# A change to a kernel

A Trainium2 kernel in raw Bass for eight cores. Each change is traced through the code before it is run; then its result is given, and at the end why.

## The inputs

From the reference program:

~~~python
kernel_name = 'mk_sandwich_d1_jaxref_2048_b9e46c'
def setup_inputs(seed: int = 0):
    np.random.seed(seed)
    _w = jnp.asarray
    def _L0_attn_setup():
        import jax, jax.numpy as jnp
        import numpy as np
        B, N, E, H = (1, 4096, 2048, 16)
        D = E // H
        DEGREE = 4
        LN_EPS = 1e-05
        ROPE_BASE = 10000.0
        def rope_cos_sin(n, d):
            inv_freq = 1.0 / ROPE_BASE ** (jnp.arange(0, d, 2, dtype=jnp.float32) / d)
            t = jnp.arange(n, dtype=jnp.float32)[:, None] * inv_freq[None, :]
            return (jnp.cos(t), jnp.sin(t))
        def apply_rope(x, cos, sin):
            x1, x2 = jnp.split(x, 2, axis=-1)
            c = cos[None, :, None, :]
            s = sin[None, :, None, :]
            return jnp.concatenate([x1 * c - x2 * s, x1 * s + x2 * c], axis=-1)
        def layernorm(x, scale, bias, eps=LN_EPS):
            m = jnp.mean(x, axis=-1, keepdims=True)
            v = jnp.var(x, axis=-1, keepdims=True)
            return (x - m) * jax.lax.rsqrt(v + eps) * scale + bias
        def polynomial_attention(q, k, v, degree, is_causal):
            a = jnp.einsum('bhnd,bhmd->bhnm', q, k) ** degree
            if is_causal:
                a = jnp.tril(a)
            denom = jnp.sum(a, axis=-1, keepdims=True)
            return jnp.einsum('bhnm,bhmd->bhnd', a / denom, v)
        key = jax.random.key(seed)
        k0, k1, k2 = jax.random.split(key, 3)
        x = jax.random.normal(k0, (B, N, E), dtype=jnp.float32)
        w_qkv = jax.random.normal(k1, (E, 3 * E), dtype=jnp.float32) * (1.0 / np.sqrt(E))
        w_out = jax.random.normal(k2, (E, E), dtype=jnp.float32) * (1.0 / np.sqrt(E))
        ln_scale = jnp.ones((D,), dtype=jnp.float32)
        ln_bias = jnp.zeros((D,), dtype=jnp.float32)
        return {'x': x, 'w_qkv': w_qkv, 'w_out': w_out, 'ln_scale': ln_scale, 'ln_bias': ln_bias}
    _L0_attn_in = _L0_attn_setup()
    def _L0_ffn_setup():
        import jax, jax.numpy as jnp
        import numpy as np
        def binarize_weight(w):
            alpha = jnp.mean(jnp.abs(w), axis=tuple(range(1, w.ndim)), keepdims=True)
            bw = jnp.where(w >= 0, 1.0, -1.0) * alpha
            return jax.lax.stop_gradient(bw - w) + w
        key = jax.random.key(seed)
        k1, k2, k3 = jax.random.split(key, 3)
        in_features, out_features = (2048, 2048)
        x = jax.random.normal(k1, (8, 2048, in_features), dtype=jnp.float32)
        std = np.sqrt(2.0 / out_features).astype(np.float32)
        weight = jax.random.normal(k2, (out_features, in_features), dtype=jnp.float32) * std
        bias = jax.random.normal(k3, (out_features,), dtype=jnp.float32) * 0.01
        return {'x': x, 'weight': weight, 'bias': bias}
    _L0_ffn_in = _L0_ffn_setup()
    _d = {
        "L0_attn_x": _L0_attn_in["x"],
        "L0_attn_w_qkv": _L0_attn_in["w_qkv"],
        "L0_attn_w_out": _L0_attn_in["w_out"],
        "L0_attn_ln_scale": _L0_attn_in["ln_scale"],
        "L0_attn_ln_bias": _L0_attn_in["ln_bias"],
        "L0_ffn_weight": _L0_ffn_in["weight"],
        "L0_ffn_bias": _L0_ffn_in["bias"],
    }
    _x0 = _d["L0_attn_x"]
    _d["L0_attn_x"] = jax.random.normal(jax.random.fold_in(jax.random.key(seed), 1), (8, 2048, 2048), dtype=_x0.dtype)
    del _x0
    return _d
~~~

## The kernel

This version passes the check below. Parts that the changes do not touch are left out, as marked.

~~~python
import contextlib
import numpy as np
import ml_dtypes
import concourse.bass as bass
import concourse.mybir as mybir
from concourse.ap import AP
from concourse.bass_utils import run_bass_kernel_spmd
F32 = mybir.dt.float32
BF16 = mybir.dt.bfloat16
FP8 = mybir.dt.float8e4
AOT = mybir.AluOpType
ACTF = mybir.ActivationFunctionType
AX = mybir.AxisListType
N = 2048
E = 2048
H = 16
D = 128
MC = 16
KC = 16
NB = 4
EPS = 1e-5
LAG = 4
BLAG = 2
SHIFT = 3
def host_consts():
    inv = 1.0 / (10000.0 ** (np.arange(0, D, 2, dtype=np.float32) / D))
    t = np.arange(N, dtype=np.float32)[:, None] * inv[None, :]
    cos = np.cos(t).astype(np.float32)
    sin = np.sin(t).astype(np.float32)
    return {
        "ctab": np.ascontiguousarray(
            np.concatenate([cos, cos], 1).astype(ml_dtypes.bfloat16)),
        "stab": np.ascontiguousarray(
            np.concatenate([-sin, sin], 1).astype(ml_dtypes.bfloat16)),
        "tri": np.triu(np.ones((128, 128), np.float32)).astype(ml_dtypes.bfloat16),
    }
class Seen:
    def __init__(self, eng):
        self.eng = eng
        self.top = {}
    def wait_ge(self, sem, value):
        if value > self.top.get(sem.name, 0):
            self.eng.wait_ge(sem, value)
            self.top[sem.name] = value
def unit(h, i, j):
    return h * 40 + 2 * i * (i + 1) + j
def attention_steps(h):
    for i in range(NB):
        nj = 4 * i + 4
        for j in range(nj):
            yield ("s", h, i, j)
        yield ("end", h, i, nj)
    yield ("spill", h, 0, 0)
def projection_steps(h):
    for m in range(MC):
        yield ("qkv", h, m, 0)
    yield ("stats", h, 0, 0)
    for m in range(MC):
        yield ("norm", h, m, 0)
    yield ("final", h, 0, 0)
def steps():
    yield ("wload", 0, 0, 0)
    yield ("wload", 1, 0, 0)
    for h in range(H + 1):
        uq = list(projection_steps(h)) if h < H else []
        ua = list(attention_steps(h - 1)) if h >= 1 else []
        ia = 0
        for iq, one in enumerate(uq):
            yield one
            want = int(round((iq + 1 - SHIFT) * len(ua) / max(1, len(uq) - SHIFT)))
            while ia < min(max(0, want), len(ua)):
                yield ua[ia]
                ia += 1
        while ia < len(ua):
            yield ua[ia]
            ia += 1
        if h + 2 < H:
            yield ("wload", h + 2, 0, 0)
        if h == 0:
            yield ("fwload", 0, 0, 0)
        elif h < H:
            yield ("fwsign", h - 1, 0, 0)
            yield ("fwload", h, 0, 0)
        else:
            yield ("fwsign", H - 1, 0, 0)
        if h == H - 1:
            yield ("wout", 0, 0, 0)
def build_nc():
    nc = bass.Bass("TRN2", target_bir_lowering=False)
    xh = nc.dram_tensor("xb", [N, E], F32, kind="ExternalInput")
    wqkv = nc.dram_tensor("wqkv", [E, 3 * E], F32, kind="ExternalInput")
    wout = nc.dram_tensor("wout", [E, E], F32, kind="ExternalInput")
    gam = nc.dram_tensor("gam", [D], F32, kind="ExternalInput")
    bet = nc.dram_tensor("bet", [D], F32, kind="ExternalInput")
    fwt = nc.dram_tensor("fwt", [E, E], F32, kind="ExternalInput")
    fb = nc.dram_tensor("fb", [E], F32, kind="ExternalInput")
    ctabh = nc.dram_tensor("ctab", [N, D], BF16, kind="ExternalInput")
    stabh = nc.dram_tensor("stab", [N, D], BF16, kind="ExternalInput")
    trih = nc.dram_tensor("tri", [128, 128], BF16, kind="ExternalInput")
    out_h = nc.dram_tensor("out", [N, E], F32, kind="ExternalOutput")
    attn_h = nc.dram_tensor("attn_sc", [MC, 128, H, 128], BF16, kind="Internal")
    sgn_h = nc.dram_tensor("sgn_sc", [E, E], FP8, kind="Internal")
    with contextlib.ExitStack() as top:
        TE = top.enter_context
        def sem(name):
            return TE(nc.semaphore(name))
        LNXT = TE(nc.sbuf_tensor("LNXT", [128, KC * N], BF16))
        GAM = TE(nc.sbuf_tensor("GAM", [128, 1], F32))
        BET = TE(nc.sbuf_tensor("BET", [128, 1], F32))
        CP = TE(nc.sbuf_tensor("CP", [128, 8], F32))
        ACC = TE(nc.sbuf_tensor("ACC", [128, E], F32))
        ONE = TE(nc.sbuf_tensor("ONE", [128, 128], F32))
        C_ZERO, C_I128, C_I2048, C_EPS, C_TWO, C_ONE = 0, 1, 2, 3, 4, 5
        def cp(col):
            return CP[:, col:col + 1]
        with contextlib.ExitStack() as sA:
            TA = sA.enter_context
            CT = TA(nc.sbuf_tensor("CT", [128, MC * 128], BF16))
            ST = TA(nc.sbuf_tensor("ST", [128, MC * 128], BF16))
            TRI = TA(nc.sbuf_tensor("TRI", [128, 128], BF16))
            DEN = [TA(nc.sbuf_tensor(f"DEN{i}", [128, 16], F32)) for i in range(2)]
            RINV = [TA(nc.sbuf_tensor(f"RINV{i}", [128, 16], F32)) for i in range(2)]
            OUTH = [TA(nc.sbuf_tensor(f"OUTH{i}", [128, N], BF16)) for i in range(2)]
            AFM = [TA(nc.sbuf_tensor(f"AFM{i}", [128, N], BF16)) for i in range(2)]
            XB = [TA(nc.sbuf_tensor(f"XB{i}", [128, E], F32)) for i in range(2)]
            LNC = [TA(nc.sbuf_tensor(f"LNC{i}", [128, E], BF16)) for i in range(2)]
            XS = TA(nc.sbuf_tensor("XS", [128, 8], F32))
            WH = [TA(nc.sbuf_tensor(f"WH{i}", [128, KC * 384], BF16)) for i in range(2)]
            QR = TA(nc.sbuf_tensor("QR", [128, MC * 256], F32))
            T1 = [TA(nc.sbuf_tensor(f"T1{i}", [128, 256], F32)) for i in range(2)]
            T2 = [TA(nc.sbuf_tensor(f"T2{i}", [128, 256], F32)) for i in range(2)]
            SUMS = TA(nc.sbuf_tensor("SUMS", [128, 32], F32))
            SS = TA(nc.sbuf_tensor("SS", [128, 32], F32))
            MEANS = TA(nc.sbuf_tensor("MEANS", [128, 32], F32))
            RQ = TA(nc.sbuf_tensor("RQ", [128, 32], F32))
            SMA = TA(nc.sbuf_tensor("SMA", [128, 32], F32))
            SMB = TA(nc.sbuf_tensor("SMB", [128, 32], F32))
            QN = TA(nc.sbuf_tensor("QN", [128, MC * 256], BF16))
            P4S = [TA(nc.sbuf_tensor(f"P4S{i}", [128, 128], F32)) for i in range(4)]
            QFM = [TA(nc.sbuf_tensor(f"QFM{i}", [128, N], BF16)) for i in range(2)]
            KFM = [TA(nc.sbuf_tensor(f"KFM{i}", [128, N], BF16)) for i in range(2)]
            VPAD = [TA(nc.sbuf_tensor(f"VPAD{i}", [128, MC * 129], BF16))
                    for i in range(2)]
            S4B = [TA(nc.sbuf_tensor(f"S4B{i}", [128, 512], BF16)) for i in range(6)]
            PQ = [TA(nc.psum_tensor(f"PQ{i}", [128, 512], F32)) for i in range(2)]
            PS = [TA(nc.psum_tensor(f"PS{i}", [128, 512], F32)) for i in range(4)]
            PV = [TA(nc.psum_tensor(f"PV{i}", [128, 512], F32)) for i in range(2)]
# ... lines 148 to 153 left out
        with contextlib.ExitStack() as sB:
            TB = sB.enter_context
            SW = TB(nc.sbuf_tensor("SW", [128, KC * E], FP8))
            X = [TB(nc.sbuf_tensor(f"X{i}", [128, E], F32)) for i in range(5)]
            Y = TB(nc.sbuf_tensor("Y", [128, E], F32))
            ALPHB = TB(nc.sbuf_tensor("ALPHB", [128, E], F32))
            JUNK = TB(nc.sbuf_tensor("JUNK", [128, E], BF16))
            LN2C = [TB(nc.sbuf_tensor(f"LN2C{i}", [128, E], BF16)) for i in range(2)]
            L2F = [TB(nc.sbuf_tensor(f"L2F{i}", [128, E], BF16)) for i in range(3)]
            AT = [TB(nc.sbuf_tensor(f"AT{i}", [128, H * 128], BF16)) for i in range(3)]
            BST = TB(nc.sbuf_tensor("BST", [128, 24], F32))
            OST = TB(nc.sbuf_tensor("OST", [128, 24], F32))
            BM = [TB(nc.sbuf_tensor(f"BM{i}", [128, 8], F32)) for i in range(5)]
            OM = [TB(nc.sbuf_tensor(f"OM{i}", [128, 8], F32)) for i in range(2)]
            CM = [TB(nc.sbuf_tensor(f"CM{i}", [128, 8], F32)) for i in range(2)]
            PB = TB(nc.psum_tensor("PB", [128, E], F32))
            PC = TB(nc.psum_tensor("PC", [128, E], F32))
        d_gam, d_bet, d_bias = sem("d_gam"), sem("d_bet"), sem("d_bias")
# ... lines 172 to 177 left out
        d_ct, d_st, d_tri = sem("d_ct"), sem("d_st"), sem("d_tri")
        d_x = [sem(f"d_x{i}") for i in range(2)]
        d_xt = [sem(f"d_xt{i}") for i in range(2)]
        d_w = [[sem(f"d_w{i}_{k}") for k in range(3)] for i in range(2)]
        d_qk = [sem(f"d_qk{k}") for k in range(2)]
        d_at = [sem(f"d_at{i}") for i in range(2)]
        d_as = [sem(f"d_as{i}") for i in range(2)]
        d_fw = [sem(f"d_fw{i}") for i in range(2)]
        d_fs = [sem(f"d_fs{i}") for i in range(2)]
        consts, ones = sem("consts"), sem("ones")
        xst, xsd, lnc = sem("xst"), sem("xsd"), sem("lnc")
        pq, t1s, t2s, vp, qr = sem("pq"), sem("t1s"), sem("t2s"), sem("vp"), sem("qr")
        sq, hst, hsd, qn, qf = sem("sq"), sem("hst"), sem("hsd"), sem("qn"), sem("qf")
        ps, s2, s4, tri, pvd = sem("ps"), sem("s2"), sem("s4"), sem("tri"), sem("pvd")
        den, lnd, rin, oh = sem("den"), sem("lnd"), sem("rin"), sem("oh")
# ... lines 193 to 200 left out
        def stage_a_over(w):
            w.wait_ge(pvd, 640)
            w.wait_ge(oh, 256)
            w.wait_ge(ala, 16)
            w.wait_ge(d_as[0], 128)
            w.wait_ge(d_as[1], 128)
            w.wait_ge(d_fs[0], 128)
            w.wait_ge(d_fs[1], 128)
        def row_steps():
            for c in range(MC + BLAG):
                if c < MC:
                    yield ("proj", c)
                if c >= BLAG:
                    yield ("ffn", c - BLAG)
        def ln_smalls_v(w, v, S, b0, stp, base, dev, nth, ready):
            for s, value in ready:
                w.wait_ge(s, value)
            v.tensor_scalar(S[:, b0 + 2:b0 + 3], S[:, b0:b0 + 1], cp(C_I2048), None,
                            AOT.mult, AOT.bypass).then_inc(stp, 1)
            v.tensor_scalar(S[:, b0 + 3:b0 + 4], S[:, b0 + 1:b0 + 2], cp(C_I2048), None,
                            AOT.mult, AOT.bypass).then_inc(stp, 1)
            w.wait_ge(stp, base + 1)
            v.tensor_tensor(S[:, b0 + 4:b0 + 5], S[:, b0 + 2:b0 + 3],
                            S[:, b0 + 2:b0 + 3], AOT.mult).then_inc(stp, 1)
            w.wait_ge(stp, base + 3)
            v.tensor_tensor(S[:, b0 + 4:b0 + 5], S[:, b0 + 3:b0 + 4],
                            S[:, b0 + 4:b0 + 5], AOT.subtract).then_inc(stp, 1)
            w.wait_ge(dev, nth + 1)
            v.reciprocal(S[:, b0 + 6:b0 + 7], S[:, b0 + 5:b0 + 6]).then_inc(stp, 1)
            w.wait_ge(stp, base + 5)
        def ln_root_s(w, s, S, b0, stp, base, dev):
            w.wait_ge(stp, base + 4)
            s.activation(S[:, b0 + 5:b0 + 6], S[:, b0 + 4:b0 + 5], ACTF.Sqrt,
                         bias=cp(C_EPS)).then_inc(dev, 1)
        def pv_unit_t(w, t, h, i, j):
            u = unit(h, i, j)
            par = h % 2
            r = j - 4 * i
            s0 = 128 * max(0, r)
            w.wait_ge(s4, u + 1)
            if r >= 0:
                w.wait_ge(tri, 16 * h + 4 * i + r + 1)
            w.wait_ge(vp, 16 * (h + 1))
            w.wait_ge(ones, 2)
            if j == 0:
                w.wait_ge(oh, 16 * h + 4 * i)
            for sub in range(max(0, r), 4):
                bank, off = sub // 2, 256 * (sub % 2)
                mm = t.matmul(PV[bank][:, off:off + 129],
                              S4B[u % 6][:, 128 * sub - s0:128 * sub - s0 + 128],
                              VPAD[par][:, j * 129:j * 129 + 129],
                              start=(j == 0 and sub % 2 == 0),
                              stop=(j == 4 * i + sub and sub % 2 == 1))
                if sub == 3:
                    mm.then_inc(pvd, 1)
        def tensor_program(t):
            w = Seen(t)
            for kind, h, a, b in steps():
                if kind == "qkv":
                    par, m, n = h % 2, a, h * 16 + a
                    w.wait_ge(d_xt[m % 2], 16 * (m // 2 + 1))
                    for k in range(3):
                        w.wait_ge(d_w[par][k], 16 * (h // 2 + 1))
                    w.wait_ge(vp, n - 1)
                    for kc in range(KC):
# ... lines 266 to 270 left out
                    mm.then_inc(pq, 1)
                elif kind == "s":
                    i, j = a, b
                    par, u = h % 2, unit(h, i, j)
                    s0 = 128 * max(0, j - 4 * i)
                    w.wait_ge(qf, 2 * (h + 1))
                    w.wait_ge(s2, u - 3)
                    t.matmul(PS[u % 4][:, 0:512 - s0],
# ... lines 279 to 281 left out
                    if j >= LAG:
                        pv_unit_t(w, t, h, i, j - LAG)
                elif kind == "end":
                    for j in range(max(0, b - LAG), b):
                        pv_unit_t(w, t, h, a, j)
# ... lines 287 to 317 left out
        def wc_plane(kc):
            return XB0B[:, 0:E] if kc % 2 == 0 else XB1B[:, E:2 * E]
        def bits_plane(kc):
            return XB0U[:, 0:E] if kc % 2 == 0 else XB1U[:, E:2 * E]
        def sg_plane(kc):
            return XB0E[:, 2 * E + (kc % 2) * E:2 * E + (kc % 2 + 1) * E]
        def vector_program(v):
# ... lines 325 to 335 left out
            for c in range(MC):
# ... lines 337 to 341 left out
                ln_smalls_v(w, v, XS, 0, xst, 7 * c + 2, xsd, c, [(xst, 7 * c + 2)])
                w.wait_ge(d_xt[b], 16 * (c // 2))
                v.tensor_scalar(LNC[b][:], XB[b][:], XS[:, 2:3], XS[:, 6:7],
                                AOT.subtract, AOT.mult).then_inc(lnc, 1)
            w.wait_ge(d_ct, 16)
            w.wait_ge(d_st, 16)
            w.wait_ge(d_tri, 16)
            w.wait_ge(ones, 4)
            for kind, h, a, bb in steps():
                par = h % 2
                if kind == "qkv":
# ... lines 353 to 358 left out
                    v.tensor_tensor(T2[b][:],
                                    AP(PQ[b], 64, [[512, 128], [128, 2], [-64, 2], [1, 64]]),
                                    AP(ST, m * 128, [[MC * 128, 128], [0, 2], [1, 128]]),
                                    AOT.mult).then_inc(t2s, 1)
                    w.wait_ge(pvd, 40 * (h - 1))
                    v.tensor_copy(VPAD[par][:, m * 129:m * 129 + 128],
                                  PQ[b][:, 256:384]).then_inc(vp, 1)
                    w.wait_ge(t1s, n + 1)
                    w.wait_ge(t2s, n + 1)
                    for k in range(2):
                        col = 2 * m + k
                        o = m * 256 + k * 128
                        v.scalar_tensor_tensor(
                            QR[:, o:o + 128], T1[b][:, k * 128:(k + 1) * 128], cp(C_ZERO),
                            T2[b][:, k * 128:(k + 1) * 128], AOT.add, AOT.add,
                            accum_out=SUMS[:, col:col + 1]).then_inc(qr, 1)
                elif kind == "stats":
                    w.wait_ge(qr, 32 * (h + 1))
                    v.tensor_scalar(MEANS[:], SUMS[:], cp(C_I128), None, AOT.mult,
                                    AOT.bypass).then_inc(hst, 1)
                    w.wait_ge(sq, 32 * (h + 1))
                    v.tensor_scalar(SMA[:], SS[:], cp(C_I128), None, AOT.mult,
                                    AOT.bypass).then_inc(hst, 1)
                    w.wait_ge(hst, 5 * h + 1)
                    v.tensor_tensor(SMB[:], MEANS[:], MEANS[:], AOT.mult).then_inc(hst, 1)
                    w.wait_ge(hst, 5 * h + 3)
                    v.tensor_tensor(SMA[:], SMA[:], SMB[:], AOT.subtract).then_inc(hst, 1)
                    w.wait_ge(hsd, h + 1)
                    v.reciprocal(RQ[:], SMB[:]).then_inc(hst, 1)
                elif kind == "norm":
                    m = a
                    w.wait_ge(hst, 5 * h + 5)
                    for k in range(2):
# ... lines 392 to 394 left out
                        v.tensor_scalar(
                            QN[:, k * N + m * 128:k * N + m * 128 + 128],
                            QR[:, o:o + 128], MEANS[:, col:col + 1], RQ[:, col:col + 1],
                            AOT.subtract, AOT.mult).then_inc(qn, 1)
                elif kind == "s" and bb - 4 * a >= 0:
                    u = unit(h, a, bb)
                    w.wait_ge(s4, u + 1)
                    v.tensor_tensor(S4B[u % 6][:, 0:128], S4B[u % 6][:, 0:128], TRI[:],
                                    AOT.mult).then_inc(tri, 1)
                elif kind == "end":
                    i = a
                    w.wait_ge(pvd, unit(h, i, bb - 1) + 1)
                    for sub in range(4):
                        bank, off = sub // 2, 256 * (sub % 2)
                        v.tensor_copy(DEN[par][:, i * 4 + sub:i * 4 + sub + 1],
                                      PV[bank][:, off + 128:off + 129]).then_inc(den, 1)
                    w.wait_ge(rin, 4 * h + i + 1)
                    w.wait_ge(d_at[par], 16 * (h // 2))
                    for sub in range(4):
                        blk = i * 4 + sub
                        bank, off = sub // 2, 256 * (sub % 2)
                        v.tensor_scalar(OUTH[par][:, blk * 128:(blk + 1) * 128],
                                        PV[bank][:, off:off + 128],
                                        RINV[par][:, blk:blk + 1], None,
                                        AOT.mult, AOT.bypass).then_inc(oh, 1)
                elif kind == "fwsign":
                    kc = h
# ... lines 422 to 504 left out
        def scalar_program(s):
# ... lines 506 to 509 left out
            w.wait_ge(d_gam, 16)
            w.wait_ge(d_bet, 16)
            for kind, h, a, bb in steps():
                par = h % 2
                if kind == "qkv":
                    m, n = a, h * 16 + a
                    w.wait_ge(hst, 5 * h)
                    for k in range(2):
                        col = 2 * m + k
                        o = m * 256 + k * 128
                        w.wait_ge(qr, 2 * n + k + 1)
                        w.wait_ge(sq, 2 * n + k - 3)
                        s.activation(P4S[col % 4][:], QR[:, o:o + 128], ACTF.Square,
                                     accum_out=SS[:, col:col + 1]).then_inc(sq, 1)
                elif kind == "stats":
                    w.wait_ge(hst, 5 * h + 4)
                    s.activation(SMB[:], SMA[:], ACTF.Sqrt, bias=cp(C_EPS)).then_inc(hsd, 1)
                elif kind == "final":
                    for k, fm in ((0, QFM), (1, KFM)):
                        w.wait_ge(d_qk[k], 16 * (h + 1))
                        s.activation(fm[par][:], fm[par][:], ACTF.Identity, bias=BET[:],
                                     scale=GAM[:]).then_inc(qf, 1)
                elif kind == "s":
                    i, j = a, bb
                    u = unit(h, i, j)
                    nj = 512 - 128 * max(0, j - 4 * i)
                    w.wait_ge(ps, u + 1)
                    s.activation(S2B[u % 4][:, 0:nj], PS[u % 4][:, 0:nj],
                                 ACTF.Square).then_inc(s2, 1)
                    w.wait_ge(s2, u + 1)
                    w.wait_ge(pvd, u - 5)
                    s.activation(S4B[u % 6][:, 0:nj], S2B[u % 4][:, 0:nj],
                                 ACTF.Square).then_inc(s4, 1)
                elif kind == "end":
                    i = a
                    w.wait_ge(den, 16 * h + 4 * i + 4)
                    w.wait_ge(oh, 16 * (h - 1))
                    s.activation(RINV[par][:, i * 4:i * 4 + 4], DEN[par][:, i * 4:i * 4 + 4],
                                 ACTF.Ln).then_inc(lnd, 1)
                    w.wait_ge(lnd, 4 * h + i + 1)
                    s.activation(RINV[par][:, i * 4:i * 4 + 4], RINV[par][:, i * 4:i * 4 + 4],
                                 ACTF.Exp, scale=-1.0).then_inc(rin, 1)
# ... lines 552 to 573 left out
        def gpsimd_program(g):
# ... lines 575 to 588 left out
            for kind, h, a, b in steps():
                par = h % 2
                if kind == "wload":
                    w.wait_ge(pq, 16 * (h - 1))
                    for k, off in enumerate((h * 128, E + h * 128, 2 * E + h * 128)):
                        g.dma_start(out=AP(WH[par], k * 128,
                                           [[KC * 384, 128], [384, 16], [1, 128]]),
                                    in_=AP(wqkv, off, [[3 * E, 128], [3 * E * 128, 16],
                                                       [1, 128]])).then_inc(d_w[par][k], 16)
                elif kind == "spill":
                    w.wait_ge(d_at[par], 16 * (h // 2 + 1))
                    g.dma_start(out=AP(attn_h, h * 128,
                                       [[H * 128, 128], [128 * H * 128, 16], [1, 128]]),
                                in_=AP(AFM[par], 0, [[N, 128], [128, 16], [1, 128]])
                                ).then_inc(d_as[par], 16)
# ... lines 604 to 610 left out
                elif kind == "fwsign":
# ... lines 612 to 654 left out
        def sync_program(y):
            w = Seen(y)
            for c in range(MC):
                b = c % 2
                w.wait_ge(lnc, c + 1)
                y.dma_start_transpose(
                    AP(LNXT, c * 128, [[KC * N, 128], [N, 16], [1, 128]]),
                    AP(LNC[b], 0, [[E, 128], [128, 16], [1, 128]])).then_inc(d_xt[b], 16)
# ... lines 663 to 678 left out
            stage_a_over(w)
# ... lines 680 to 688 left out
        def _(t):
            tensor_program(t)
        @block.vector
        def _(v):
            vector_program(v)
        @block.scalar
        def _(s):
            scalar_program(s)
        @block.gpsimd
        def _(g):
            gpsimd_program(g)
        @block.sync
        def _(y):
            sync_program(y)
    return nc
_CACHE = {}
# ... lines 705 to 725 left out
~~~

## The check

Each version is built for the chip and then run in the instruction-level simulator with its race detector on. The run must end, and the outputs must be finite and agree with the reference within bounds. A version can fail by a data race, a semaphore race, a deadlock, NaN or inf, wrong values, a read of memory that it has not written, or a refusal by the build. The simulator fills memory that was never written with NaN and refuses most reads of bytes that still belong to an earlier tile.

## Change 1, to the kernel above

~~~diff
--- before.py
+++ after.py
@@ -21,7 +21,6 @@
 EPS = 1e-5
 LAG = 4
 BLAG = 2
-SHIFT = 3
 def host_consts():
     inv = 1.0 / (10000.0 ** (np.arange(0, D, 2, dtype=np.float32) / D))
     t = np.arange(N, dtype=np.float32)[:, None] * inv[None, :]
@@ -44,46 +43,66 @@
             self.top[sem.name] = value
 def unit(h, i, j):
     return h * 40 + 2 * i * (i + 1) + j
+def width(i, j):
+    return 512 - 128 * max(0, j - 4 * i)
+def squared_by_vector(h, u):
+    return h >= H - 2 and u % 2 == 1
 def attention_steps(h):
-    for i in range(NB):
-        nj = 4 * i + 4
-        for j in range(nj):
-            yield ("s", h, i, j)
-        yield ("end", h, i, nj)
-    yield ("spill", h, 0, 0)
-def projection_steps(h):
-    for m in range(MC):
-        yield ("qkv", h, m, 0)
-    yield ("stats", h, 0, 0)
-    for m in range(MC):
-        yield ("norm", h, m, 0)
-    yield ("final", h, 0, 0)
+    order = [(i, j) for i in range(NB) for j in range(4 * i + 4)]
+    slot, place = [], 0
+    for k, (i, j) in enumerate(order):
+        place = max(place + (3 if j == 0 and i > 0 else 0), k + LAG)
+        slot.append(place)
+        place += 0 if j % 2 == 0 else 1
+    done = 0
+    for k in range(max(slot) + 1):
+        if k < len(order):
+            i, j = order[k]
+            yield 0.35 + 0.65 * width(i, j) / 512, ("s", h, i, j)
+        while done < len(order) and slot[done] <= k:
+            i, j = order[done]
+            yield 0.0, ("pv", h, i, j)
+            if j == 4 * i + 1 or j == 4 * i + 3:
+                yield 0.0, ("epi", h, i, (j - 4 * i) // 2)
+            done += 1
+    yield 0.0, ("spill", h, 0, 0)
 def steps():
     yield ("wload", 0, 0, 0)
     yield ("wload", 1, 0, 0)
-    for h in range(H + 1):
-        uq = list(projection_steps(h)) if h < H else []
-        ua = list(attention_steps(h - 1)) if h >= 1 else []
-        ia = 0
-        for iq, one in enumerate(uq):
-            yield one
-            want = int(round((iq + 1 - SHIFT) * len(ua) / max(1, len(uq) - SHIFT)))
-            while ia < min(max(0, want), len(ua)):
-                yield ua[ia]
-                ia += 1
+    for p in range(H + 2):
+        ua = list(attention_steps(p - 2)) if p >= 2 else []
+        total = sum(weight for weight, _ in ua)
+        done, ia, normed = 0.0, 0, 0
+        if 1 <= p <= H:
+            yield ("stats", p - 1, 0, 0)
+        for m in range(MC):
+            if 1 <= p <= H:
+                while normed < min(MC, (m + 1) * 16 / 13):
+                    yield ("norm", p - 1, normed, 0)
+                    normed += 1
+                if m == 12:
+                    yield ("final", p - 1, 0, 0)
+                if m == 15:
+                    yield ("gain", p - 1, 0, 0)
+            for q in range(4):
+                if p < H:
+                    yield ("qkv", p, m, q)
+                while ia < len(ua) and done <= total * (4 * m + q + 1) / 64:
+                    done += ua[ia][0]
+                    yield ua[ia][1]
+                    ia += 1
+            if m == 1 and 1 <= p and p + 1 < H:
+                yield ("wload", p + 1, 0, 0)
+            if m == 2 and 1 <= p <= H:
+                yield ("fwload", p - 1, 0, 0)
+            if m == 8 and 1 <= p <= H:
+                yield ("fwsign", p - 1, 0, 0)
+            if m == 14 and 1 <= p <= H:
+                yield ("fwstore", p - 1, 0, 0)
         while ia < len(ua):
-            yield ua[ia]
+            yield ua[ia][1]
             ia += 1
-        if h + 2 < H:
-            yield ("wload", h + 2, 0, 0)
-        if h == 0:
-            yield ("fwload", 0, 0, 0)
-        elif h < H:
-            yield ("fwsign", h - 1, 0, 0)
-            yield ("fwload", h, 0, 0)
-        else:
-            yield ("fwsign", H - 1, 0, 0)
-        if h == H - 1:
+        if p == H - 1:
             yield ("wout", 0, 0, 0)
 def build_nc():
     nc = bass.Bass("TRN2", target_bir_lowering=False)
@@ -118,33 +137,36 @@
             CT = TA(nc.sbuf_tensor("CT", [128, MC * 128], BF16))
             ST = TA(nc.sbuf_tensor("ST", [128, MC * 128], BF16))
             TRI = TA(nc.sbuf_tensor("TRI", [128, 128], BF16))
-            DEN = [TA(nc.sbuf_tensor(f"DEN{i}", [128, 16], F32)) for i in range(2)]
             RINV = [TA(nc.sbuf_tensor(f"RINV{i}", [128, 16], F32)) for i in range(2)]
             OUTH = [TA(nc.sbuf_tensor(f"OUTH{i}", [128, N], BF16)) for i in range(2)]
             AFM = [TA(nc.sbuf_tensor(f"AFM{i}", [128, N], BF16)) for i in range(2)]
             XB = [TA(nc.sbuf_tensor(f"XB{i}", [128, E], F32)) for i in range(2)]
-            LNC = [TA(nc.sbuf_tensor(f"LNC{i}", [128, E], BF16)) for i in range(2)]
+            LNC = TA(nc.sbuf_tensor("LNC", [128, 2 * E], BF16))
             XS = TA(nc.sbuf_tensor("XS", [128, 8], F32))
             WH = [TA(nc.sbuf_tensor(f"WH{i}", [128, KC * 384], BF16)) for i in range(2)]
             QR = TA(nc.sbuf_tensor("QR", [128, MC * 256], F32))
             T1 = [TA(nc.sbuf_tensor(f"T1{i}", [128, 256], F32)) for i in range(2)]
             T2 = [TA(nc.sbuf_tensor(f"T2{i}", [128, 256], F32)) for i in range(2)]
-            SUMS = TA(nc.sbuf_tensor("SUMS", [128, 32], F32))
-            SS = TA(nc.sbuf_tensor("SS", [128, 32], F32))
+            QST = TA(nc.sbuf_tensor("QST", [128, 192], F32))
             MEANS = TA(nc.sbuf_tensor("MEANS", [128, 32], F32))
             RQ = TA(nc.sbuf_tensor("RQ", [128, 32], F32))
             SMA = TA(nc.sbuf_tensor("SMA", [128, 32], F32))
             SMB = TA(nc.sbuf_tensor("SMB", [128, 32], F32))
+            SMC = TA(nc.sbuf_tensor("SMC", [128, 32], F32))
             QN = TA(nc.sbuf_tensor("QN", [128, MC * 256], BF16))
-            P4S = [TA(nc.sbuf_tensor(f"P4S{i}", [128, 128], F32)) for i in range(4)]
             QFM = [TA(nc.sbuf_tensor(f"QFM{i}", [128, N], BF16)) for i in range(2)]
             KFM = [TA(nc.sbuf_tensor(f"KFM{i}", [128, N], BF16)) for i in range(2)]
             VPAD = [TA(nc.sbuf_tensor(f"VPAD{i}", [128, MC * 129], BF16))
                     for i in range(2)]
-            S4B = [TA(nc.sbuf_tensor(f"S4B{i}", [128, 512], BF16)) for i in range(6)]
+            S4B = [TA(nc.sbuf_tensor(f"S4B{i}", [128, 512], BF16)) for i in range(5)]
+            S4B += [LNC[:, 2064 + i * 512:2064 + (i + 1) * 512] for i in range(3)]
             PQ = [TA(nc.psum_tensor(f"PQ{i}", [128, 512], F32)) for i in range(2)]
             PS = [TA(nc.psum_tensor(f"PS{i}", [128, 512], F32)) for i in range(4)]
-            PV = [TA(nc.psum_tensor(f"PV{i}", [128, 512], F32)) for i in range(2)]
+            PV = TA(nc.psum_tensor("PV", [128, 1024], F32))
+            def vpad(h, off, n):
+                if h % 3 < 2:
+                    return VPAD[h % 3][:, off:off + n]
+                return LNC[:, off:off + n]
             XB0B = XB[0].bitcast(BF16)
             XB1B = XB[1].bitcast(BF16)
             S2B = [XB1B[:, i * 512:(i + 1) * 512] for i in range(4)]
@@ -187,9 +209,9 @@
         consts, ones = sem("consts"), sem("ones")
         xst, xsd, lnc = sem("xst"), sem("xsd"), sem("lnc")
         pq, t1s, t2s, vp, qr = sem("pq"), sem("t1s"), sem("t2s"), sem("vp"), sem("qr")
-        sq, hst, hsd, qn, qf = sem("sq"), sem("hst"), sem("hsd"), sem("qn"), sem("qf")
+        qst, hst, hsd, qn, qf = sem("qst"), sem("hst"), sem("hsd"), sem("qn"), sem("qf")
         ps, s2, s4, tri, pvd = sem("ps"), sem("s2"), sem("s4"), sem("tri"), sem("pvd")
-        den, lnd, rin, oh = sem("den"), sem("lnd"), sem("rin"), sem("oh")
+        s4v, rin, oh = sem("s4v"), sem("rin"), sem("oh")
         sg, absd, ala = sem("sg"), sem("absd"), sem("ala")
         pal, alb = sem("pal"), sem("alb")
         pb, pc = sem("pb"), sem("pc")
@@ -198,9 +220,19 @@
                                        sem("orc"), sem("l2c"))
         mul, yb, ysq, cst, csd, xsh, fin = (sem("mul"), sem("yb"), sem("ysq"), sem("cst"),
                                             sem("csd"), sem("xsh"), sem("fin"))
+        s4_at = {}
+        by_vector = by_scalar = 0
+        for u in range(40 * H):
+            if squared_by_vector(u // 40, u):
+                by_vector += 1
+                s4_at[u] = (s4v, by_vector)
+            else:
+                by_scalar += 1
+                s4_at[u] = (s4, by_scalar)
         def stage_a_over(w):
             w.wait_ge(pvd, 640)
             w.wait_ge(oh, 256)
+            w.wait_ge(d_qk[1], 256)
             w.wait_ge(ala, 16)
             w.wait_ge(d_as[0], 128)
             w.wait_ge(d_as[1], 128)
@@ -232,58 +264,54 @@
             w.wait_ge(stp, base + 4)
             s.activation(S[:, b0 + 5:b0 + 6], S[:, b0 + 4:b0 + 5], ACTF.Sqrt,
                          bias=cp(C_EPS)).then_inc(dev, 1)
-        def pv_unit_t(w, t, h, i, j):
-            u = unit(h, i, j)
-            par = h % 2
-            r = j - 4 * i
-            s0 = 128 * max(0, r)
-            w.wait_ge(s4, u + 1)
-            if r >= 0:
-                w.wait_ge(tri, 16 * h + 4 * i + r + 1)
-            w.wait_ge(vp, 16 * (h + 1))
-            w.wait_ge(ones, 2)
-            if j == 0:
-                w.wait_ge(oh, 16 * h + 4 * i)
-            for sub in range(max(0, r), 4):
-                bank, off = sub // 2, 256 * (sub % 2)
-                mm = t.matmul(PV[bank][:, off:off + 129],
-                              S4B[u % 6][:, 128 * sub - s0:128 * sub - s0 + 128],
-                              VPAD[par][:, j * 129:j * 129 + 129],
-                              start=(j == 0 and sub % 2 == 0),
-                              stop=(j == 4 * i + sub and sub % 2 == 1))
-                if sub == 3:
-                    mm.then_inc(pvd, 1)
         def tensor_program(t):
             w = Seen(t)
             for kind, h, a, b in steps():
                 if kind == "qkv":
                     par, m, n = h % 2, a, h * 16 + a
-                    w.wait_ge(d_xt[m % 2], 16 * (m // 2 + 1))
-                    for k in range(3):
-                        w.wait_ge(d_w[par][k], 16 * (h // 2 + 1))
-                    w.wait_ge(vp, n - 1)
-                    for kc in range(KC):
+                    if b == 0:
+                        w.wait_ge(d_xt[m % 2], 16 * (m // 2 + 1))
+                        for k in range(3):
+                            w.wait_ge(d_w[par][k], 16 * (h // 2 + 1))
+                        w.wait_ge(vp, n - 1)
+                    for kc in range(4 * b, 4 * b + 4):
                         mm = t.matmul(
                             PQ[m % 2][:, 0:384],
                             LNXT[:, kc * N + m * 128:kc * N + m * 128 + 128],
                             WH[par][:, kc * 384:(kc + 1) * 384],
                             start=(kc == 0), stop=(kc == KC - 1))
-                    mm.then_inc(pq, 1)
+                    if b == 3:
+                        mm.then_inc(pq, 1)
                 elif kind == "s":
                     i, j = a, b
                     par, u = h % 2, unit(h, i, j)
-                    s0 = 128 * max(0, j - 4 * i)
+                    s0 = 512 - width(i, j)
                     w.wait_ge(qf, 2 * (h + 1))
                     w.wait_ge(s2, u - 3)
                     t.matmul(PS[u % 4][:, 0:512 - s0],
                              KFM[par][:, j * 128:(j + 1) * 128],
                              QFM[par][:, i * 512 + s0:(i + 1) * 512],
                              start=True, stop=True).then_inc(ps, 1)
-                    if j >= LAG:
-                        pv_unit_t(w, t, h, i, j - LAG)
-                elif kind == "end":
-                    for j in range(max(0, b - LAG), b):
-                        pv_unit_t(w, t, h, a, j)
+                elif kind == "pv":
+                    i, j = a, b
+                    u = unit(h, i, j)
+                    r = j - 4 * i
+                    s0 = 512 - width(i, j)
+                    w.wait_ge(*s4_at[u])
+                    if r >= 0:
+                        w.wait_ge(tri, 16 * h + 4 * i + r + 1)
+                    w.wait_ge(vp, 16 * (h + 1))
+                    w.wait_ge(ones, 5)
+                    for sub in range(max(0, r), 4):
+                        if j == 0 and sub % 2 == 0:
+                            w.wait_ge(oh, 16 * h + 4 * i + sub - 2)
+                        mm = t.matmul(
+                            PV[:, 256 * sub:256 * sub + 129],
+                            S4B[u % 8][:, 128 * sub - s0:128 * sub - s0 + 128],
+                            vpad(h, j * 129, 129),
+                            start=(j == 0 and sub % 2 == 0),
+                            stop=(j == 4 * i + sub and sub % 2 == 1))
+                    mm.then_inc(pvd, 1)
             stage_a_over(w)
             for nb in range(4):
                 mm = t.matmul(PC[:, nb * 512:(nb + 1) * 512], ONE[:],
@@ -341,15 +369,19 @@
                                        AOT.mult, accum_out=XS[:, 1:2]).then_inc(xst, 1)
                 ln_smalls_v(w, v, XS, 0, xst, 7 * c + 2, xsd, c, [(xst, 7 * c + 2)])
                 w.wait_ge(d_xt[b], 16 * (c // 2))
-                v.tensor_scalar(LNC[b][:], XB[b][:], XS[:, 2:3], XS[:, 6:7],
+                v.tensor_scalar(LNC[:, b * E:(b + 1) * E], XB[b][:], XS[:, 2:3], XS[:, 6:7],
                                 AOT.subtract, AOT.mult).then_inc(lnc, 1)
             w.wait_ge(d_ct, 16)
             w.wait_ge(d_st, 16)
-            w.wait_ge(d_tri, 16)
             w.wait_ge(ones, 4)
+            w.wait_ge(d_xt[0], 128)
+            w.wait_ge(d_xt[1], 128)
+            v.memset(AP(LNC, 128, [[2 * E, 128], [129, 16], [1, 1]]), 1.0).then_inc(ones, 1)
+            w.wait_ge(d_gam, 16)
+            w.wait_ge(d_bet, 16)
             for kind, h, a, bb in steps():
                 par = h % 2
-                if kind == "qkv":
+                if kind == "qkv" and bb == 3:
                     m, n = a, h * 16 + a
                     b = m % 2
                     w.wait_ge(pq, n + 1)
@@ -360,34 +392,35 @@
                                     AP(PQ[b], 64, [[512, 128], [128, 2], [-64, 2], [1, 64]]),
                                     AP(ST, m * 128, [[MC * 128, 128], [0, 2], [1, 128]]),
                                     AOT.mult).then_inc(t2s, 1)
-                    w.wait_ge(pvd, 40 * (h - 1))
-                    v.tensor_copy(VPAD[par][:, m * 129:m * 129 + 128],
-                                  PQ[b][:, 256:384]).then_inc(vp, 1)
                     w.wait_ge(t1s, n + 1)
                     w.wait_ge(t2s, n + 1)
+                    v.tensor_tensor(QR[:, m * 256:(m + 1) * 256], T1[b][:], T2[b][:],
+                                    AOT.add).then_inc(qr, 1)
+                    w.wait_ge(qr, n + 1)
+                    w.wait_ge(hst, 7 * h)
                     for k in range(2):
                         col = 2 * m + k
                         o = m * 256 + k * 128
-                        v.scalar_tensor_tensor(
-                            QR[:, o:o + 128], T1[b][:, k * 128:(k + 1) * 128], cp(C_ZERO),
-                            T2[b][:, k * 128:(k + 1) * 128], AOT.add, AOT.add,
-                            accum_out=SUMS[:, col:col + 1]).then_inc(qr, 1)
+                        v.bn_stats(QST[:, col * 6:col * 6 + 6],
+                                   QR[:, o:o + 128]).then_inc(qst, 1)
                 elif kind == "stats":
-                    w.wait_ge(qr, 32 * (h + 1))
-                    v.tensor_scalar(MEANS[:], SUMS[:], cp(C_I128), None, AOT.mult,
+                    w.wait_ge(qst, 32 * (h + 1))
+                    me, ve, mo, vo = (AP(QST, k, [[192, 128], [6, 32]]) for k in (1, 2, 4, 5))
+                    v.tensor_tensor(SMA[:], me, mo, AOT.add).then_inc(hst, 1)
+                    v.tensor_tensor(SMB[:], me, mo, AOT.subtract).then_inc(hst, 1)
+                    v.tensor_tensor(SMC[:], ve, vo, AOT.add).then_inc(hst, 1)
+                    w.wait_ge(hst, 7 * h + 2)
+                    v.tensor_tensor(SMB[:], SMB[:], SMB[:], AOT.mult).then_inc(hst, 1)
+                    v.tensor_scalar(MEANS[:], SMA[:], 0.5, None, AOT.mult,
                                     AOT.bypass).then_inc(hst, 1)
-                    w.wait_ge(sq, 32 * (h + 1))
-                    v.tensor_scalar(SMA[:], SS[:], cp(C_I128), None, AOT.mult,
-                                    AOT.bypass).then_inc(hst, 1)
-                    w.wait_ge(hst, 5 * h + 1)
-                    v.tensor_tensor(SMB[:], MEANS[:], MEANS[:], AOT.mult).then_inc(hst, 1)
-                    w.wait_ge(hst, 5 * h + 3)
-                    v.tensor_tensor(SMA[:], SMA[:], SMB[:], AOT.subtract).then_inc(hst, 1)
+                    w.wait_ge(hst, 7 * h + 4)
+                    v.scalar_tensor_tensor(SMC[:], SMB[:], 32.0, SMC[:], AOT.mult,
+                                           AOT.add).then_inc(hst, 1)
                     w.wait_ge(hsd, h + 1)
                     v.reciprocal(RQ[:], SMB[:]).then_inc(hst, 1)
                 elif kind == "norm":
                     m = a
-                    w.wait_ge(hst, 5 * h + 5)
+                    w.wait_ge(hst, 7 * h + 7)
                     for k in range(2):
                         col = 2 * m + k
                         o = m * 256 + k * 128
@@ -396,26 +429,31 @@
                             QN[:, k * N + m * 128:k * N + m * 128 + 128],
                             QR[:, o:o + 128], MEANS[:, col:col + 1], RQ[:, col:col + 1],
                             AOT.subtract, AOT.mult).then_inc(qn, 1)
-                elif kind == "s" and bb - 4 * a >= 0:
-                    u = unit(h, a, bb)
-                    w.wait_ge(s4, u + 1)
-                    v.tensor_tensor(S4B[u % 6][:, 0:128], S4B[u % 6][:, 0:128], TRI[:],
-                                    AOT.mult).then_inc(tri, 1)
-                elif kind == "end":
-                    i = a
-                    w.wait_ge(pvd, unit(h, i, bb - 1) + 1)
-                    for sub in range(4):
-                        bank, off = sub // 2, 256 * (sub % 2)
-                        v.tensor_copy(DEN[par][:, i * 4 + sub:i * 4 + sub + 1],
-                                      PV[bank][:, off + 128:off + 129]).then_inc(den, 1)
-                    w.wait_ge(rin, 4 * h + i + 1)
+                elif kind == "gain":
+                    for k, fm in ((0, QFM), (1, KFM)):
+                        w.wait_ge(d_qk[k], 16 * (h + 1))
+                        v.tensor_scalar(fm[par][:], fm[par][:], GAM[:], BET[:], AOT.mult,
+                                        AOT.add).then_inc(qf, 1)
+                elif kind == "s" and squared_by_vector(h, unit(h, a, bb)):
+                    u, nj = unit(h, a, bb), width(a, bb)
+                    w.wait_ge(s2, u + 1)
+                    w.wait_ge(pvd, u - 7)
+                    v.tensor_tensor(S4B[u % 8][:, 0:nj], S2B[u % 4][:, 0:nj],
+                                    S2B[u % 4][:, 0:nj], AOT.mult).then_inc(s4v, 1)
+                elif kind == "epi":
+                    i, half = a, bb
+                    blk = i * 4 + 2 * half
+                    w.wait_ge(pvd, unit(h, i, 4 * i + 2 * half + 1) + 1)
+                    v.reciprocal(RINV[par][:, blk:blk + 2],
+                                 AP(PV, half * 512 + 128, [[1024, 128], [256, 2]])
+                                 ).then_inc(rin, 1)
+                    w.wait_ge(rin, 8 * h + 2 * i + half + 1)
                     w.wait_ge(d_at[par], 16 * (h // 2))
-                    for sub in range(4):
-                        blk = i * 4 + sub
-                        bank, off = sub // 2, 256 * (sub % 2)
-                        v.tensor_scalar(OUTH[par][:, blk * 128:(blk + 1) * 128],
-                                        PV[bank][:, off:off + 128],
-                                        RINV[par][:, blk:blk + 1], None,
+                    for sub in range(2 * half, 2 * half + 2):
+                        v.tensor_scalar(OUTH[par][:, (i * 4 + sub) * 128:
+                                                  (i * 4 + sub + 1) * 128],
+                                        PV[:, 256 * sub:256 * sub + 128],
+                                        RINV[par][:, i * 4 + sub:i * 4 + sub + 1], None,
                                         AOT.mult, AOT.bypass).then_inc(oh, 1)
                 elif kind == "fwsign":
                     kc = h
@@ -507,48 +545,29 @@
             w.wait_ge(consts, 6)
             for c in range(MC):
                 ln_root_s(w, s, XS, 0, xst, 7 * c + 2, xsd)
-            w.wait_ge(d_gam, 16)
-            w.wait_ge(d_bet, 16)
             for kind, h, a, bb in steps():
-                par = h % 2
-                if kind == "qkv":
+                if kind == "qkv" and bb == 3:
                     m, n = a, h * 16 + a
-                    w.wait_ge(hst, 5 * h)
-                    for k in range(2):
-                        col = 2 * m + k
-                        o = m * 256 + k * 128
-                        w.wait_ge(qr, 2 * n + k + 1)
-                        w.wait_ge(sq, 2 * n + k - 3)
-                        s.activation(P4S[col % 4][:], QR[:, o:o + 128], ACTF.Square,
-                                     accum_out=SS[:, col:col + 1]).then_inc(sq, 1)
+                    w.wait_ge(t2s, n + 1)
+                    w.wait_ge(pvd, 40 * (h - 2))
+                    s.activation(vpad(h, m * 129, 128), PQ[m % 2][:, 256:384],
+                                 ACTF.Identity).then_inc(vp, 1)
                 elif kind == "stats":
-                    w.wait_ge(hst, 5 * h + 4)
-                    s.activation(SMB[:], SMA[:], ACTF.Sqrt, bias=cp(C_EPS)).then_inc(hsd, 1)
-                elif kind == "final":
-                    for k, fm in ((0, QFM), (1, KFM)):
-                        w.wait_ge(d_qk[k], 16 * (h + 1))
-                        s.activation(fm[par][:], fm[par][:], ACTF.Identity, bias=BET[:],
-                                     scale=GAM[:]).then_inc(qf, 1)
+                    w.wait_ge(hst, 7 * h + 6)
+                    s.activation(SMB[:], SMC[:], ACTF.Sqrt, bias=cp(C_EPS),
+                                 scale=1.0 / 128.0).then_inc(hsd, 1)
                 elif kind == "s":
                     i, j = a, bb
-                    u = unit(h, i, j)
-                    nj = 512 - 128 * max(0, j - 4 * i)
+                    u, nj = unit(h, i, j), width(i, j)
                     w.wait_ge(ps, u + 1)
+                    w.wait_ge(*s4_at[max(0, u - 4)])
                     s.activation(S2B[u % 4][:, 0:nj], PS[u % 4][:, 0:nj],
                                  ACTF.Square).then_inc(s2, 1)
-                    w.wait_ge(s2, u + 1)
-                    w.wait_ge(pvd, u - 5)
-                    s.activation(S4B[u % 6][:, 0:nj], S2B[u % 4][:, 0:nj],
-                                 ACTF.Square).then_inc(s4, 1)
-                elif kind == "end":
-                    i = a
-                    w.wait_ge(den, 16 * h + 4 * i + 4)
-                    w.wait_ge(oh, 16 * (h - 1))
-                    s.activation(RINV[par][:, i * 4:i * 4 + 4], DEN[par][:, i * 4:i * 4 + 4],
-                                 ACTF.Ln).then_inc(lnd, 1)
-                    w.wait_ge(lnd, 4 * h + i + 1)
-                    s.activation(RINV[par][:, i * 4:i * 4 + 4], RINV[par][:, i * 4:i * 4 + 4],
-                                 ACTF.Exp, scale=-1.0).then_inc(rin, 1)
+                    if not squared_by_vector(h, u):
+                        w.wait_ge(s2, u + 1)
+                        w.wait_ge(pvd, u - 7)
+                        s.activation(S4B[u % 8][:, 0:nj], S2B[u % 4][:, 0:nj],
+                                     ACTF.Square).then_inc(s4, 1)
             stage_a_over(w)
             for kind, c in row_steps():
                 if kind == "proj":
@@ -595,12 +614,12 @@
                                            [[KC * 384, 128], [384, 16], [1, 128]]),
                                     in_=AP(wqkv, off, [[3 * E, 128], [3 * E * 128, 16],
                                                        [1, 128]])).then_inc(d_w[par][k], 16)
-                elif kind == "spill":
-                    w.wait_ge(d_at[par], 16 * (h // 2 + 1))
-                    g.dma_start(out=AP(attn_h, h * 128,
-                                       [[H * 128, 128], [128 * H * 128, 16], [1, 128]]),
-                                in_=AP(AFM[par], 0, [[N, 128], [128, 16], [1, 128]])
-                                ).then_inc(d_as[par], 16)
+                elif kind == "s" and b - 4 * a >= 0:
+                    u = unit(h, a, b)
+                    w.wait_ge(d_tri, 16)
+                    w.wait_ge(*s4_at[u])
+                    g.tensor_tensor(S4B[u % 8][:, 0:128], S4B[u % 8][:, 0:128], TRI[:],
+                                    AOT.mult).then_inc(tri, 1)
                 elif kind == "fwload":
                     kc = h
                     w.wait_ge(lnc, 16)
@@ -608,7 +627,7 @@
                     g.dma_start(out=wc_plane(kc),
                                 in_=fwt[kc * 128:(kc + 1) * 128, :]
                                 ).then_inc(d_fw[kc % 2], 16)
-                elif kind == "fwsign":
+                elif kind == "fwstore":
                     kc = h
                     w.wait_ge(sg, kc + 1)
                     g.dma_start(out=sgn_h[kc * 128:(kc + 1) * 128, :],
@@ -659,7 +678,7 @@
                 w.wait_ge(lnc, c + 1)
                 y.dma_start_transpose(
                     AP(LNXT, c * 128, [[KC * N, 128], [N, 16], [1, 128]]),
-                    AP(LNC[b], 0, [[E, 128], [128, 16], [1, 128]])).then_inc(d_xt[b], 16)
+                    AP(LNC, b * E, [[2 * E, 128], [128, 16], [1, 128]])).then_inc(d_xt[b], 16)
             for kind, h, a, b in steps():
                 par = h % 2
                 if kind == "final":
@@ -676,6 +695,11 @@
                         AP(AFM[par], 0, [[N, 128], [128, 16], [1, 128]]),
                         AP(OUTH[par], 0, [[N, 128], [128, 16], [1, 128]])
                     ).then_inc(d_at[par], 16)
+                    w.wait_ge(d_at[par], 16 * (h // 2 + 1))
+                    y.dma_start(out=AP(attn_h, h * 128,
+                                       [[H * 128, 128], [128 * H * 128, 16], [1, 128]]),
+                                in_=AP(AFM[par], 0, [[N, 128], [128, 16], [1, 128]])
+                                ).then_inc(d_as[par], 16)
             stage_a_over(w)
             for c in range(MC):
                 w.wait_ge(l2c, c + 1)
~~~

### Trace

1. The diff, hunk by hunk.
 - Constants and `steps()`: `SHIFT` goes; `width` and `squared_by_vector` arrive. Pass p now carries projection p, normalisation p-1 and attention p-2. New step kinds are `pv`, `epi`, `gain` and `fwstore`, and `qkv` is split into four quarters.
 - Stage A buffers: DEN, P4S, SUMS and SS go. QST and SMC arrive. LNC becomes one [128, 4096] tensor that also holds a third V buffer and S4B slots 5 to 7. PV becomes one [128, 1024] tensor.
 - Semaphores: `sq`, `den` and `lnd` go; `qst` and `s4v` arrive. `s4_at` maps each unit to a semaphore and value. `stage_a_over` gains `d_qk[1]`.
 - Tensor: quartered qkv; `pv` is a step of its own, with per-bank `oh` waits.
 - Vector: the ones memset into LNC, bn_stats statistics, `gain`, some second squarings, and `epi`.
 - Scalar: V copy, Sqrt, first squaring, most second squarings.
 - GpSimd: the TRI multiply and `fwstore`; the spill moves to sync.

2. Space and LNC carving. Removed per partition: DEN 128 bytes, P4S 2048, SUMS and SS 256, one S4B slot 1024. Added: QST 768 and SMC 128. The total shrinks. The V part of LNC ends at 15*129+129 = 2064, where S4B slot 5 begins; slot 7 ends at 2064+1536 = 3600, below 4096. The memset touches columns 128, 257, ..., 2063, the 129th column of each block. PSUM stays at 2+4+2 = 8 banks.

3. Does the reuse of LNC race with the transposes? Vector runs `w.wait_ge(d_xt[0], 128)` and `w.wait_ge(d_xt[1], 128)` before the memset, which covers all eight transposes of each parity. Scalar's first V copy into LNC is for h = 2 and follows `w.wait_ge(t2s, n + 1)`, an increment vector makes after that memset. Tensor waits for `ones` 5 before any `pv`. The other increments of `ones` are left out, and the printed `w.wait_ge(ones, 4)` stands before the fifth.

4. V rotation. Projection h writes slot h%3 after `w.wait_ge(pvd, 40 * (h - 2))`. For h = 3 that is 40, all the units of head 0, the previous user of slot 0. For h = 15 it is 520, heads 0 to 12. The reuse is ordered.

5. PQ. Vector's T1 and T2 products read the bank, then scalar reads it after `t2s` reaches n+1. The Vector queue is strict FIFO, so the earlier T1 read precedes it. Tensor's `vp` wait of n-1 then covers the bank written two row blocks before.

6. Statistics. Seven `hst` increments occur per head: three sums, a square, the mean, the combination and the reciprocal. Scalar's Sqrt waits for 7h+6, the reciprocal waits for `hsd` h+1, and norm waits for 7h+7. With 64 values in each half, the sum of squared deviations is ve+vo+32*(me-mo)^2 if bn_stats gives count times variance per half. `scale=1.0 / 128.0` then gives the variance. The Trainium skill does not say what bn_stats writes, so this rests on that layout.

7. QR reuse: is QR block m overwritten before norm of the prior head reads it? At m = 0, `normed < 1.23` emits norm 0 and 1 before qkv 0; at m = 12 all sixteen are out. Both are vector instructions, and the overwriting write follows `w.wait_ge(t1s, n + 1)`, an increment vector makes after those reads.

8. PV banks. Unit j = 0 of group i waits at sub 0 for `oh` 16h+4i-2 and at sub 2 for 16h+4i. Each `epi` half adds 2, so the waits match the release of bank 0, then bank 1. Half 0 waits for the unit at r = 1; later units r = 2 and 3 write only subs 2 and 3, in the other bank. No collision follows.

9. The squaring chain, traced at its first unit. Attention of head 0 begins in pass 2 with ("s", 0, 0, 0), u = 0. Tensor waits for `qf` 2, and `s2` -3 adds nothing. It writes PS[0] and increments `ps` to 1. The prior `gain` of head 0 was in pass 1 and needs no squaring. So tensor can reach this matmul.

10. Scalar at u = 0 runs, in order:
 `w.wait_ge(ps, u + 1)`
 `w.wait_ge(*s4_at[max(0, u - 4)])`
 then the first `Square` into S2B[0] with `.then_inc(s2, 1)`, then the second into S4B with `.then_inc(s4, 1)`.
 Question: what does the second wait ask for when u < 4? The index is max(0, -4) = 0. The table loop treats u = 0 first: `squared_by_vector(0, 0)` needs h >= 14, so it is false, `by_scalar` becomes 1, and `s4_at[0] = (s4, 1)`. The wait is therefore `s4 >= 1`, not an empty wait.

11. Could that wait be dropped or already met? `Seen.wait_ge` skips only when the value is not above the recorded top. For `s4` the top is 0 on first use, and 1 > 0, so a real wait is issued. The only printed increment of `s4` is the second squaring, on scalar. The first such instruction is that of u = 0, after the wait in the same in-order program. Vector's squarings increment `s4v`, and only for heads 14 and 15. The removed code counted `s4` as u+1 with no offset, so no earlier increment can be assumed in the left-out scalar lines. Scalar waits for an increment that only its own later instruction can make.

12. A middle trip shows the intent: u = 20 waits for `s4_at[16]` = (s4, 17), the reader that frees S2B[0], and 17 is already scheduled ahead. Only units 0 to 3 are clamped; u = 1 to 3 would pass once unit 0 was done, since (s4, 1) would then hold. Unit 0 alone is fatal.

13. What the others do then. GpSimd, at the diagonal step u = 0, waits for `s4_at[0]` = (s4, 1). Tensor blocks no later than s(4), which needs `s2` >= 1. Vector stops at a later `pq` or `pvd` wait. None can raise `s4`, so nothing breaks the stall.

14. Remaining places. S4B slot reuse waits for `pvd` u-7, the completion of unit u-8. Vector's second squaring waits for `s2` u+1 and the same `pvd`. The GpSimd multiply has SBUF operands only, which that engine can reach. The sync spill waits for `d_at[par]` 16*(h//2+1) before reading AFM. `stage_a_over` now waits for 16 transposes on `d_qk[1]`, 256. None of these fails ahead of step 10.

15. Weighing. Passes 0 and 1 show no race or unwritten read in the printed lines, and no new operand looks illegal. The first attention unit meets a wait on its own future increment, on every schedule. The forecast is that the run stops at scalar's first squaring of head 0, a hang, before any attention value exists.

Verdict before the run: it deadlocks (chance of passing: 2 in 100).

### Result

The version deadlocked.

~~~text
DeadlockException: Deadlock detected!
simulate(): machine quiescent with 5 timeline(s) still parked — deadlock:
  Core 0: ACT waits for an instruction of its own.
  Core 0: ACT is stuck at I-16352 (EventSemaphore, just before kernel.py:564): s4 (Sem164) is 0 and must be >= 1. ACT I-16355 (Activation, kernel.py:569) would add 1, but comes 3 instructions after this wait, on the same engine; 599 more instructions would add to it.
  Core 0: PL is stuck at I-20705 (EventSemaphore, just before kernel.py:621): s4 (Sem164) is 0 and must be >= 1. ACT I-16355 (Activation, kernel.py:569) would add 1, but comes 3 instructions after I-16352, where ACT is stuck; 599 more instructions would add to it.
  Core 0: DVE is stuck at I-11753 (EventSemaphore, just before kernel.py:388): pq (Sem152) is 33 and must be >= 34. PE I-653 (Matmult, kernel.py:278) would add 1, but comes 9 instructions after I-644, where PE is stuck; 222 more instructions would add to it.
  Core 0: PE is stuck at I-644 (EventSemaphore, just before kernel.py:291): s2 (Sem163) is 0 and must be >= 1. ACT I-16353 (Activation, kernel.py:564) would add 1, but comes 1 instruction after I-16352, where ACT is stuck; 639 more instructions would add to it.
  Core 0: SP is stuck at I-21474 (EventSemaphore, just before kernel.py:688): qn (Sem160) is 38 and must be >= 64. DVE I-11762 (TensorScalarPtr, kernel.py:428) would add 1, but comes 9 instructions after I-11753, where DVE is stuck; 473 more instructions would add to it.
~~~

## Trying a fix

Steps 10 and 11 name the fault. ACT I-16352 is the clamped wait for `s4` >= 1, and its own I-16355 is the unit 0 squaring. PL, PE, DVE and SP park behind it. Units 0 to 3 need no wait, since `S2B` is still unused.

~~~diff
--- before.py
+++ after.py
@@ -561,5 +561,6 @@
                     u, nj = unit(h, i, j), width(i, j)
                     w.wait_ge(ps, u + 1)
-                    w.wait_ge(*s4_at[max(0, u - 4)])
+                    if u >= 4:
+                        w.wait_ge(*s4_at[u - 4])
                     s.activation(S2B[u % 4][:, 0:nj], PS[u % 4][:, 0:nj],
                                  ACTF.Square).then_inc(s2, 1)
~~~

Units 0 to 3 now start on `ps` alone, and later units still wait for the reader of their `S2B` slot, by `s4` or `s4v`. Every other printed wait of attention names an earlier step, and `pvd` u-7 stays behind the latest `pv` slot. What may be hidden is a race or wrong value in the attention passes, the bn_stats layout, or a left-out wait around `wout` and the weight planes. The printed lines speak for a pass. Chance of passing: 80 in 100.

The patched version passed the check.

The run confirms the cause and that no second fault fails the check; the patched version was not run on a chip. The patch cures the fault and gives up nothing. "`S2B` is still unused" is false of the memory: `S2B` is carved from `XB1B`, which held rows of x; `ps` orders those uses. "Every other printed wait of attention names an earlier step" is false too: `w.wait_ge(ps, u + 1)` names its own step, on another engine.

## Why change 1 failed

The rule comes from the code and the message: an engine runs its own program in order, so a wait that only a later instruction of that engine can satisfy never ends. Before the change scalar did both squarings, and its own `w.wait_ge(s2, u + 1)` in each unit, on an increment made after the previous unit's reader, kept each reader of a slot ahead of the next write, so no such wait stood there.

A chip would hang too (not run): the wait is an instruction, and unsatisfiable semaphore waits are a cause of hangs the Trainium skill lists for kernels.

The trace in hindsight. The forecast was right, by the right cause. Steps 10 and 11 decided it. Step 13 said tensor blocks "no later than s(4)", needing `s2` >= 1, and PE is at that value. Vector's stop, given there as a `pq` or `pvd` wait, is at `pq`.

The recounts of LNC columns, `hst`, the V rotation and the `oh` waits hold. Step 6 rested on a guessed bn_stats layout, and steps 3 and 11 partly on left-out lines. The failing run settles step 11's: `s4` was 0. It does not settle the layout; the patched version, which leaves those lines alone and passes, does so for the simulator.

To carry over. When a slot-reuse wait is rewritten from an arithmetic threshold (harmless here when zero or negative, since `Seen.wait_ge` skips it) to a table lookup, or is newly written as one, evaluate the first trips: a clamped index can name the current unit's own later increment.
